# A change to a kernel

A Trainium2 kernel in raw Bass. Each change is traced through the code before it is run; then its result is given, and at the end why.

## The inputs

From the reference program:

~~~python
kernel_name = 'mk_xattn_ffn_d2_seqx_r8_188b6d'
~~~

The reference program's inputs, by name, type and shape:

~~~text
x: float32 [4, 256, 256]
itok_BxS_13_99985: int32 [4, 256]
ctx_2048: float32 [4, 256, 256]
L0_ffn_Wq: float32 [256, 256]
L0_ffn_Wk: float32 [256, 256]
L0_ffn_Wv: float32 [256, 256]
L0_ffn_Wo: float32 [256, 256]
L0_ffn_w_ln1: float32 [256]
L0_ffn_w_ln2: float32 [256]
L0_ffn_Wr: float32 [8, 256]
L0_ffn_Wg: float32 [8, 512, 256]
L0_ffn_Wu: float32 [8, 512, 256]
L0_ffn_Wd: float32 [8, 256, 512]
L1_xattn_w: float32 [256]
L1_xattn_u: float32 [256]
L1_ffn_w1: float32 [1024, 256]
L1_ffn_w2: float32 [256, 1024]
~~~

## The kernel

This version passes the check below. Parts that the changes do not touch are left out, as marked.

~~~python
import concourse.bass as bass
from concourse import mybir
from contextlib import ExitStack
def mixed_block_kernel(nc, x, ids, ctx_t, wqkv_t, wo_t, wr_t, wexp, ln1, ln2, decay, decay_row, bonus, w1_t, w2_t, out):
    F = mybir.dt.float32
    R = mybir.dt.float32r
    BF = mybir.dt.bfloat16
    I32 = mybir.dt.int32
    U32 = mybir.dt.uint32
    ALU = mybir.AluOpType
    ACT = mybir.ActivationFunctionType
    AX = mybir.AxisListType.X
    P = 128
    D = 256
    KC = D // P
    N = x.shape[0]
    NT = N // P
    B = 4
    S = N // B
    TB = S // P
    NE_A = ctx_t.shape[1]
    H = 16
    HD = D // H
    NE = wexp.shape[0]
    INTER = 512
    IC = INTER // P
    WE = wexp.shape[2]
# ... lines 28 to 31 left out
    EPS = 1e-5
# ... lines 33 to 35 left out
    with ctx:
        base = ctx.enter_context(ExitStack())
        def sb(scope, name, shape, dt=F):
            return scope.enter_context(nc.sbuf_tensor(name, shape, dt))
        def sem(name):
            return ctx.enter_context(nc.semaphore(name))
        x_sb = sb(base, "x_sb", [P, NT, D])
        res = sb(base, "res", [P, NT, D])
        ctx_sb = sb(base, "ctx_sb", [P, KC, NE_A * D])
        h_t = sb(base, "h_t", [P, KC, N])
        wqkv = sb(base, "wqkv", [P, KC, 3 * D])
        wo = sb(base, "wo", [P, KC, D])
        wr = sb(base, "wr", [P, KC, NE])
        w1q = sb(base, "w1q", [P, KC, F1], BF)
        w2q = sb(base, "w2q", [P, FC, D], BF)
        ident = sb(base, "ident", [P, P])
# ... lines 52 to 62 left out
        ln2_row = sb(base, "ln2_row", [P, D])
# ... lines 64 to 66 left out
        t_row = sb(base, "t_row", [KC, KC, S])
        w_neg = sb(base, "w_neg", [P, KC])
        e_bias = sb(base, "e_bias", [P, KC])
        ids_sb = sb(base, "ids_sb", [P, NT], I32)
# ... lines 71 to 82 stand in the diff
        gate = sb(base, "gate", [P, 4, NT])
        sel_f = sb(base, "sel_f", [P, 2, NT])
# ... lines 85 to 104 left out
        slot_tok = sb(base, "slot_tok", [P, NSE], I32)
        wabs = sb(base, "wabs", [P, 2])
# ... lines 107 to 112 stand in the diff
        scope_p = ExitStack()
        ring_hi = sb(scope_p, "ring_hi", [P, RING * WE - H // 2 * S])
        q_pack2 = sb(scope_p, "q_pack2", [P, H // 2, S], R)
# ... lines 116 to 129 left out
        a_u = sb(scope_a, "a_u", [P, 2, D])
        a_sig = sb(scope_a, "a_sig", [P, 2, D])
        a_act = sb(scope_a, "a_act", [P, 2, D])
        a_acthi = sb(scope_a, "a_acthi", [P, 2, KC, P], R)
# ... lines 134 to 146 left out
        rden = sb(scope_b, "rden", [P, 2, H])
        if CLEAR > 0:
            clear = sb(scope_b, "clear", [P, CLEAR])
        q_pack0 = sb(scope_b, "q_pack0", [P, H // 2, S], R)
# ... lines 151 to 160 stand in the diff
        ho_t = sb(scope_e, "ho_t", [P, 2, KC, P])
        x2_n = sb(scope_e, "x2_n", [P, 2, D])
        x2_t = sb(scope_e, "x2_t", [P, 2, KC, P])
# ... lines 164 to 199 left out
        bank = [ctx.enter_context(nc.psum_tensor(f"bank{i}", [P, 512], F)) for i in range(8)]
        qk_dram = nc.dram_tensor("qk_dram", (B, 2, 2, P, KC * S), F, kind="Internal").ap()
# ... lines 202 to 210 left out
        consts = sem("consts")
# ... lines 212 to 214 left out
        stats_in = [sem(f"stats_in{i}") for i in range(5)]
        rstd_in = [sem(f"rstd_in{i}") for i in range(5)]
# ... lines 217 to 220 left out
        w_scale_in = sem("w_scale_in")
# ... lines 222 to 228 left out
        a_u_in = sem("a_u_in")
        a_sig_in = sem("a_sig_in")
        a_act_in = sem("a_act_in")
        a_tr2 = sem("a_tr2")
        a_hi2_in = sem("a_hi2_in")
        a_lo2_in = sem("a_lo2_in")
        a_down = sem("a_down")
# ... lines 236 to 240 left out
        b_xn = sem("b_xn")
# ... lines 242 to 245 left out
        b_lo = sem("b_lo")
        parts_out = [sem(f"parts_out{b}") for b in range(B)]
        pack_in = [sem(f"pack_in{b}") for b in range(B)]
        pack_ones = sem("pack_ones")
        b_v = sem("b_v")
        b_vaug = sem("b_vaug")
        s_done = sem("s_done")
        max_done = sem("max_done")
        nm_tr = sem("nm_tr")
        nm_row = sem("nm_row")
# ... lines 256 to 260 left out
        o_copied = sem("o_copied")
        ep_ot = sem("ep_ot")
        ep_h = sem("ep_h")
        ep_ht = sem("ep_ht")
        ep_htc = sem("ep_htc")
        ep_wo = sem("ep_wo")
        ep_xn = sem("ep_xn")
        ep_xt = sem("ep_xt")
        ep_xtc = sem("ep_xtc")
        ep_lg = sem("ep_lg")
        ep_lgc = sem("ep_lgc")
        x12_in = sem("x12_in")
        xn_out = [sem(f"xn_out{i}") for i in range(2)]
# ... lines 274 to 319 left out
        d_out = sem("d_out")
        out_done = [sem(f"out_done{i}") for i in range(2)]
# ... lines 322 to 354 stand in the diff
        KEY_BANK = [4, 5, 7, 3]
        EXP_BANK = [6, 2, 6, 2]
# ... lines 357 to 362 left out
        def _(sp):
            xv = x.rearrange("(i p) d -> p i d", p=P)
            sp.dma_start(x_sb[:, 0:2, :], xv[:, 0:2, :]).then_inc(in_x[0], 16)
            sp.dma_start(ctx_sb[:, :, :], ctx_t.rearrange("(k p) e f -> p k (e f)", p=P)).then_inc(in_ctx, 16)
            sp.dma_start(ids_sb[:, :], ids).then_inc(in_small, 16)
            sp.dma_start(x_sb[:, 2:NT, :], xv[:, 2:NT, :]).then_inc(in_x[1], 16)
            for dst, src in ((ln1_sb, ln1), (ln2_row, ln2.to_broadcast([P, D])), (decay_sb, decay), (w_row, decay_row), (bonus_sb, bonus)):
                sp.dma_start(dst[:, :], src).then_inc(in_small, 16)
# ... lines 371 to 380 left out
            def load_pack(b):
# ... lines 382 to 386 left out
                for qk, pack, order in ((0, q_pack, (0, 1, 0)), (1, k_pack, (0, 0, 1))):
                    for odd in range(2):
                        for c, part in enumerate(order):
                            r0 = 64 * odd + HD * c
                            src = qk_dram[b, qk, part].rearrange("(o d c) (k n) -> o d (c k) n", o=2, d=HD, k=KC)[odd]
                            sp.dma_start(pack[b][r0:r0 + HD, :, :].bitcast(F), src).then_inc(pack_in[b], 16)
            def store_parts(b):
                for qk in range(2):
                    sp.wait_ge(b_lo, 2 * b + qk + 1)
                    sp.dma_start(qk_dram[b, qk].rearrange("l p (k n) -> p l k n", k=KC),
                                 qk_parts[:, qk, :, :, :].bitcast(F)).then_inc(parts_out[b], 16)
            def store_max(b):
                sp.wait_ge(nm_row, b + 1)
                for odd in range(2):
                    r0 = 64 * odd + 3 * HD
                    sp.dma_start(q_pack[b][r0:r0 + 1, :, :].bitcast(F), negmax_t[odd:H:2, :].bitcast(F)).then_inc(nm_in[b], 16)
            def store_x2(i):
                sp.wait_ge(ep_xn, i + 1)
                sp.dma_start(xn_dram[i * P:(i + 1) * P, :], x2_n[:, i % 2, :]).then_inc(xn_out[i % 2], 16)
            store_parts(0)
            load_pack(0)
# ... lines 408 to 416 stand in the diff
            for i in range(TB):
                store_x2(i)
# ... lines 419 to 421 left out
            sp.wait_ge(st_done, 3 * H)
# ... lines 423 to 436 left out
        def _(pool):
            g = nc.gpsimd
            chain = [0]
            def link(ins):
                chain[0] += 1
                ins.then_inc(pool_chain, 1)
                pool.wait_ge(pool_chain, chain[0])
# ... lines 444 to 450 stand in the diff
                            base=0, pattern=[[-1, P]], channel_multiplier=1).then_inc(consts, 1)
            for i in range(2):
                rsqrt(0, i).then_inc(rstd_in[0], 1)
# ... lines 454 to 460 left out
            for i in range(2, NT):
                rsqrt(0, i).then_inc(rstd_in[0], 1)
# ... lines 463 to 482 left out
            pool.sem_inc(consts, 1)
            for b in range(2):
                g.memset(k_pack[b][:, :, :].bitcast(F), 1.0).then_inc(pack_ones, 1)
            pool.wait_ge(in_attn_w, 48)
            pool.wait_ge(in_small, 96)
            for k in range(KC):
                last = g.tensor_scalar(wqkv[:, k, :], wqkv[:, k, :], ln1_sb[:, k:k + 1], 1.0, ALU.mult, ALU.mult)
            last.then_inc(wqkv_scaled, 1)
            for i in range(NT):
# ... lines 492 to 504 stand in the diff
            for i in range(2):
                g.memset(v_aug[:, i, :, :, :], 1.0).then_inc(pack_ones, 1)
# ... lines 507 to 513 left out
            for m in range(NP + HP):
                if m < NP:
                    for n in (2 * m, 2 * m + 1):
                        pool.wait_ge(exp_done, n + 1)
                        diag = E_sb[:, n % E_RING, :]
                        g.affine_select(out=diag[:, 0:P], in_=diag[:, 0:P], compare_op=ALU.is_ge, fill=0.0,
                                        base=0, pattern=[[1, P]], channel_multiplier=-1)
# ... lines 521 to 531 stand in the diff
            for u in range(2):
                pool.wait_ge(xn_out[u], 16 * (NT // 2))
# ... lines 534 to 541 left out
            pool.wait_ge(stats_in[2], NT)
            for i in range(NT):
                g.tensor_tensor(x_sb[:, i, :], x_sb[:, i, :], res[:, i, :], ALU.add).then_inc(x12_in, 1)
# ... lines 545 to 595 left out
        def _(act):
# ... lines 597 to 611 left out
            def a_shares2(i):
                act.wait_ge(a_down, 2 * i + 1)
                if i >= 2:
                    act.wait_ge(a_x, i - 1)
                for e in range(2):
                    last = a.activation(a_y[:, i % 2, e, :], bank[2][:, e * D:(e + 1) * D], ACT.Copy,
                                        scale=emask[:, e, i:i + 1])
                last.then_inc(a_y01, 1)
            def b_turned(i):
                act.wait_ge(b_tr, i + 1)
                a.activation(h_t[:, :, i * P:(i + 1) * P], bank[6][:, 0:D].rearrange("p (k n) -> p k n", k=KC),
                             ACT.Copy).then_inc(b_ht, 1)
            def b_high(m):
                b, qk = m // 2, m % 2
                act.wait_ge(b_qk, m + 1)
                if b >= 1:
                    act.wait_ge(parts_out[b - 1], 32)
                a.activation(qk_parts[:, qk, 0, :, :], bank[7][:, :].rearrange("p (k n) -> p k n", k=KC),
                             ACT.Copy, scale=(HD ** -0.5 if qk == 0 else 1.0)).then_inc(b_hi, 1)
            a_first(0)
# ... lines 632 to 657 stand in the diff
                    act.wait_ge(av_done, H * (b - 1))
# ... lines 659 to 673 stand in the diff
                    for n in (2 * m, 2 * m + 1):
                        act.wait_ge(st_done, n + 1)
                        if n >= E_RING:
                            act.wait_ge(av_done, n - E_RING + 1)
# ... lines 678 to 699 stand in the diff
                act.wait_ge(m_tr, s + 1)
                if s >= 2:
                    act.wait_ge(m_u, s - 1)
                a.activation(xg_hi[:, s % 2, :, :].rearrange("p k n -> p (k n)"), bank[0][:, 0:D],
                             ACT.Copy).then_inc(m_xhi, 1)
            def m_silu(s):
                act.wait_ge(m_g, s + 1)
                a.activation(sil[:, s % 2, :], bank[1 + s % 2][:, :], ACT.Silu).then_inc(m_sil, 1)
            def m_ahigh(s):
                act.wait_ge(m_at, s + 1)
                a.activation(act_hi[:, s % 2, :, :].rearrange("p k n -> p (k n)"), bank[5][:, :],
                             ACT.Copy).then_inc(m_ahi, 1)
# ... lines 712 to 791 left out
        def _(dve):
            v = nc.vector
            chain = [0]
            def link(ins):
                chain[0] += 1
                ins.then_inc(dve_chain, 1)
                dve.wait_ge(dve_chain, chain[0])
# ... lines 799 to 801 left out
            def normalise(dst, kind, i, src, factor=None):
                return v.tensor_scalar(dst, src, mv[:, kind, i, 0:1],
                                       rs[:, kind, i:i + 1] if factor is None else factor,
                                       ALU.subtract, ALU.mult)
# ... lines 806 to 849 left out
            def a_gate(i):
                dve.wait_ge(a_sig_in, i + 1)
                if i >= 2:
                    dve.wait_ge(a_tr2, i - 1)
                v.tensor_tensor(a_act[:, i % 2, :], a_sig[:, i % 2, :], a_u[:, i % 2, :], ALU.mult)\
                    .then_inc(a_act_in, 1)
            def a_low2(i):
                dve.wait_ge(a_hi2_in, i + 1)
                v.tensor_tensor(a_actlo[:, i % 2, :, :].rearrange("p k n -> p (k n)"), bank[5][:, 0:D],
                                a_acthi[:, i % 2, :, :].rearrange("p k n -> p (k n)").bitcast(F), ALU.subtract)\
                    .then_inc(a_lo2_in, 1)
            def a_others(i):
                dve.wait_ge(a_down, 2 * (i + 1))
                dve.wait_ge(a_y01, i + 1)
                for e in range(2):
                    y = a_y[:, i % 2, e, :]
                    last = v.scalar_tensor_tensor(y, bank[3][:, e * D:(e + 1) * D], emask[:, 2 + e, i:i + 1], y,
                                                  ALU.mult, ALU.add)
                last.then_inc(a_y_in, 1)
            def b_stats(i):
                dve.wait_ge(a_x, i + 1)
# ... lines 871 to 880 stand in the diff
                v.scalar_tensor_tensor(qk_parts[:, qk, 1, :, :], bank[7][:, :].rearrange("p (k n) -> p k n", k=KC),
                                       HD ** -0.5 if qk == 0 else 1.0, qk_parts[:, qk, 0, :, :].bitcast(F),
                                       ALU.mult, ALU.subtract).then_inc(b_lo, 1)
            def quantise(step):
                j = step // 3
                raw, dst = ((w1_raw, w1q), (w2_raw, w2q))[j]
                if step % 3 == 0:
                    link(v.tensor_scalar(raw, raw, wscale[:, j:j + 1], MAGIC, ALU.mult, ALU.add))
                elif step % 3 == 1:
                    link(v.tensor_scalar(raw, raw, MAGIC + 1.0, MAGIC - 1.0, ALU.min, ALU.max))
                else:
                    last = v.tensor_scalar(dst[:, :, :].rearrange("p k n -> p (k n)"), raw, MAGIC, None, ALU.subtract)
                    if j == 1:
                        last.then_inc(w_quant, 1)
            def row_max(m):
                b, h = where(m)
# ... lines 897 to 904 stand in the diff
                        out=junk[:, m % 2, t * P:t * P + keys], in0=row_banks(b)[h % 2][:, t * P:t * P + keys],
                        in1=causal[:, 2 * P - keys:2 * P], scale=1.0, scalar=-3e38, op0=ALU.add, op1=ALU.max,
                        accum_out=negmax[:, b % 2, t, h:h + 1])
                last.then_inc(max_done, 1)
            a_low(0)
            a_low(1)
            for i in range(2, 4):
                stats(0, i, x_sb[:, i, :])
# ... lines 913 to 928 stand in the diff
                if i + 1 < NT:
# ... lines 930 to 979 stand in the diff
                piece = slice(e * WE + j * WE // W_PIECES, e * WE + (j + 1) * WE // W_PIECES)
                link(v.tensor_copy(we_hi[:, piece], we_lo[:, piece].bitcast(F)))
                low = v.tensor_tensor(we_lo[:, piece], we_lo[:, piece].bitcast(F), we_hi[:, piece].bitcast(F),
                                      ALU.subtract)
# ... lines 984 to 1004 stand in the diff
            link(last)
# ... lines 1006 to 1009 left out
            v.tensor_tensor(picked[:, 0:NT, :], onehot[:, 0, :, :], onehot[:, 1, :, :], ALU.add).then_inc(picked_in, 1)
# ... lines 1011 to 1162 left out
        def _(pe):
            t_ = nc.tensor
# ... lines 1165 to 1168 left out
            def transpose_d(dst, src, chunks=KC, idt=None):
                for k in range(chunks):
                    last = t_.transpose(dst[:, k * P:(k + 1) * P], src[:, k * P:(k + 1) * P],
                                        ident[:, :] if idt is None else idt)
                return last
# ... lines 1174 to 1193 left out
            def a_middle(i):
                pe.wait_ge(a_act_in, i + 1)
                if i >= 1:
                    pe.wait_ge(a_lo2_in, i)
                transpose_d(bank[5], a_act[:, i % 2, :]).then_inc(a_tr2, 1)
            def a_lower(i, c):
                pe.wait_ge(a_lo2_in, i + 1)
                if i >= 1:
                    pe.wait_ge(a_y01 if c == 0 else a_y_in, i)
                a_product(i, c, a_acthi, a_actlo, bank[2 + c][:, :]).then_inc(a_down, 1)
            def b_turn(i):
                pe.wait_ge(b_xn, i + 1)
                if i >= 1:
                    pe.wait_ge(b_ht, i)
                transpose_d(bank[6], xn_b[:, i % 2, :]).then_inc(b_tr, 1)
            def b_product(n):
                b, qk = n // 2, n % 2
                if n == 0:
                    pe.wait_ge(wqkv_scaled, 1)
                    pe.wait_ge(w_scale_in, 1)
                else:
                    pe.wait_ge(b_lo, n)
                pe.wait_ge(b_ht, TB * (b + 1))
                for m in range(KC):
                    for k in range(KC):
                        last = t_.matmul(bank[7][:, m * S:(m + 1) * S],
# ... lines 1220 to 1274 stand in the diff
                pe.wait_ge(max_done, H * (b + 1))
                for t in range(TB):
                    last = t_.transpose(row_banks(b)[0][0:H, t * P:(t + 1) * P], negmax[:, b % 2, t, :], ident[:, :])
                last.then_inc(nm_tr, 1)
            def heads_of(r):
                b, j = r // HP, r % HP
                return b, j, [slice(64 * odd, 64 * odd + 3 * HD) for odd in range(2)]
            def score_row_pair(r):
# ... lines 1283 to 1294 stand in the diff
                            last.then_inc(s_done, 1)
            def score_col_pair(r):
# ... lines 1297 to 1308 left out
            def weighted_values(g):
                b = 4 * g // H
# ... lines 1311 to 1319 stand in the diff
                        r = slice(32 * (n % 4), 32 * (n % 4) + 32)
                        E = E_sb[:, n % E_RING, :]
                        if half == 0:
                            t_.matmul(dst[r, 0:S], v_aug[:, b % 2, 0, h, :], E[:, 0:S], start=True, stop=False)
# ... lines 1324 to 1390 stand in the diff
            for i in range(NT):
                reps = NT - i
                last = t_.matmul(bank[1][:, (i + 1) * NE:(NT + 1) * NE].rearrange("p (i e) -> p i e", i=reps),
# ... lines 1394 to 1462 left out
            def c_keys(i):
                b, tt = i // TB, i % TB
                dst = keys_of(b)
# ... lines 1466 to 1472 left out
            def c_result(i):
# ... lines 1474 to 1480 left out
                for j, (st, now) in enumerate(((q_st, e_now), (p_st, e_v))):
                    for k in range(KC):
                        dst = bank[i % 2][:, (1 - j) * D + k * P:(1 - j) * D + (k + 1) * P]
# ... lines 1484 to 1537 left out
def kernel(**inputs):
# ... lines 1539 to 1543 left out
    P, D = 128, 256
    x = arr("x")
    wg, wu, wd = arr("L0_ffn_Wg"), arr("L0_ffn_Wu"), arr("L0_ffn_Wd")
    NE, INTER = wg.shape[0], wg.shape[1]
# ... lines 1548 to 1550 left out
    heads, hd = 16, 16
    chunk, part = np.divmod(np.arange(D), P)
    odd_dim, jj = np.divmod(part, heads // 4)
    odd, dim = np.divmod(odd_dim, hd)
# ... lines 1555 to 1583 left out
~~~

## The check

Each version is built for the chip and then run in the instruction-level simulator with its race detector on. The run must end, and the outputs must be finite and agree with the reference within bounds. A version can fail by a data race, a semaphore race, a deadlock, NaN or inf, wrong values, a read of memory that it has not written, or a refusal by the build. The simulator fills memory that was never written with NaN and refuses most reads of bytes that still belong to an earlier tile.

## Change 1, to the kernel above

~~~diff
--- before.py
+++ after.py
@@ -71,12 +71,12 @@
         ids_f = sb(base, "ids_f", [P, NT])
         ge = sb(base, "ge", [P, 3, NT])
         emask = sb(base, "emask", [P, NE_A, NT])
-        neghalf = sb(base, "neghalf", [P, 1])
+        neghalf = sb(base, "neghalf", [P, 2])
         stat6 = sb(base, "stat6", [P, 2, 6])
         mv = sb(base, "mv", [P, 5, NT, 2])
         rs = sb(base, "rs", [P, 5, NT])
         rs_tmp = sb(base, "rs_tmp", [P, 5, NT, 3])
-        rs_qkv = sb(base, "rs_qkv", [P, NT])
+        rs_b = sb(base, "rs_b", [P, NT, 2])
         logit = sb(base, "logit", [P, NT, NE])
         top8 = sb(base, "top8", [P, NT, 8])
         top8i = sb(base, "top8i", [P, NT, 8], U32)
@@ -107,6 +107,10 @@
         wmean = sb(base, "wmean", [P, 2])
         wscale = sb(base, "wscale", [P, 2])
         YB = 4
+        scope_q = ExitStack()
+        qk_parts = sb(scope_q, "qk_parts", [P, 2, 2, KC, S], R)
+        xn_b = sb(scope_q, "xn_b", [P, 2, D])
+        scope_q.close()
         yc = sb(base, "yc", [P, YB, 2, D])
         hc = sb(base, "hc", [P, 2, D])
         RING = 3
@@ -151,10 +155,6 @@
         k_pack0 = sb(scope_b, "k_pack0", [P, H // 2, S], R)
         q_pack = (q_pack0, q_pack2, q_pack1, q_pack0)
         k_pack = (k_pack0, k_pack2, k_pack1, k_pack0)
-        scope_q = ExitStack()
-        qk_parts = sb(scope_q, "qk_parts", [P, 2, 2, KC, S], R)
-        xn_b = sb(scope_q, "xn_b", [P, 2, D])
-        scope_q.close()
         scope_e = ExitStack()
         o_t = sb(scope_e, "o_t", [P, H // 4, S])
         h_tok = sb(scope_e, "h_tok", [P, 2, D])
@@ -322,33 +322,22 @@
         block = ctx.enter_context(nc.Block())
         NP = B * H // 2
         HP = H // 2
-        ROWS = [[8, 9], [10], [11, 12], [13], [14, 15], [16], [17, 18], [19], [20, 21], [22], [23], [],
-                [24, 25], [26], [27, 28], [29], [30, 31]] + [[]] * (NP + HP - 17)
-        NM_AT = {5: 1, 11: 2, 17: 3}
-        FIRST_HEADS = [0] * NT + [3, 6, 9, 12, H]
+        LEAD = 12
+        NM_AT = {(b + 1) * HP - LEAD: b for b in range(1, B)}
+        P_AT = {1: 6, 3: 7}
+        QUANT_AT = 2
         W_PIECES = 4
-        V_AT = 1
-        QUANT_AT = 3
         SPLIT_AT = [2 * HP, 3 * HP]
-        EP_OT = [1, 2]
-        EP_HT = [2, 3]
-        EP_WO = [3, 4]
-        EP_RMS = [4, 5]
-        EP_XT = [5, 6]
-        EP_LG = [6, 7]
-        def ep_banks(i):
-            return (bank[2], bank[3]) if i == NT - 1 else (bank[0], bank[1])
-        def x2_bank(i):
-            return ep_banks(i)[i % 2]
+        EP_OT, EP_HT, EP_WO, EP_RMS, EP_XT, EP_LG = 1, 2, 3, 4, 5, 6
+        V_AT = 4
+        EP_X, EP_Y, EP_Z = 0, 1, 7
         def row_banks(b):
             return bank[0:2] if b == 0 else bank[2:4]
-        def first_heads(i):
-            return range(FIRST_HEADS[i], FIRST_HEADS[i + 1])
         def where(n):
             return n // H, n % H
-        def ep_tiles(m, at):
+        def ep_batch(m, at):
             b, hp = m // HP, m % HP
-            return [(b - 1) * TB + t for t in range(TB) if b >= 1 and hp == at[t]]
+            return b - 1 if b >= 1 and hp == at else None
         def quad_at(m):
             g = m // 2 - 1
             return g if m % 2 == 0 and 0 <= g < NP // 2 else None
@@ -408,9 +397,9 @@
             store_parts(1)
             load_pack(1)
             store_parts(2)
-            store_parts(3)
             store_max(0)
             load_pack(2)
+            store_parts(3)
             store_max(1)
             load_pack(3)
             store_max(2)
@@ -444,7 +433,7 @@
             def rsqrt(kind, i):
                 pool.wait_ge(stats_in[kind], i + 1)
                 link(g.tensor_scalar(rs_tmp[:, kind, i, 0:1], mv[:, kind, i, 1:2], EPS, 1.0, ALU.add, ALU.mult))
-                return g.tensor_tensor(rs[:, kind, i:i + 1], rs_tmp[:, kind, i, 0:1], neghalf[:, :], ALU.pow)
+                return g.tensor_tensor(rs[:, kind, i:i + 1], rs_tmp[:, kind, i, 0:1], neghalf[:, 0:1], ALU.pow)
             link(g.memset(neghalf[:, :], -0.5))
             link(g.memset(ident[:, :], 0.0))
             g.affine_select(out=ident[:, :], in_=ident[:, :], compare_op=ALU.not_equal, fill=1.0,
@@ -492,13 +481,10 @@
                 pool.wait_ge(a_y_in, i + 1)
                 link(g.tensor_tensor(x_sb[:, i, :], x_sb[:, i, :], a_y[:, i % 2, 0, :], ALU.add))
                 g.tensor_tensor(x_sb[:, i, :], x_sb[:, i, :], a_y[:, i % 2, 1, :], ALU.add).then_inc(a_x, 1)
-                link(rsqrt(1, i))
-                link(g.tensor_tensor(rs_tmp[:, 1, i, 1:2], rs[:, 1, i:i + 1], rs[:, 1, i:i + 1], ALU.mult))
-                link(g.tensor_tensor(rs_tmp[:, 1, i, 1:2], rs_tmp[:, 1, i, 1:2], mv[:, 1, i, 1:2], ALU.mult))
-                link(g.tensor_scalar(rs_tmp[:, 1, i, 1:2], rs_tmp[:, 1, i, 1:2], EPS, 1.0, ALU.add, ALU.mult))
-                link(g.tensor_tensor(rs_tmp[:, 1, i, 2:3], rs_tmp[:, 1, i, 1:2], neghalf[:, :], ALU.pow))
-                g.tensor_tensor(rs_qkv[:, i:i + 1], rs[:, 1, i:i + 1], rs_tmp[:, 1, i, 2:3], ALU.mult)\
-                    .then_inc(rstd_in[1], 1)
+                pool.wait_ge(stats_in[1], i + 1)
+                g.tensor_scalar(rs_tmp[:, 1, i, 0:1], mv[:, 1, i, 1:2], EPS, 1.0, ALU.add, ALU.mult)
+                link(g.tensor_scalar(rs_tmp[:, 1, i, 1:2], mv[:, 1, i, 1:2], 1.0 + EPS, EPS * EPS, ALU.mult, ALU.add))
+                g.tensor_tensor(rs_b[:, i, :], rs_tmp[:, 1, i, 0:2], neghalf[:, :], ALU.pow).then_inc(rstd_in[1], 1)
             pool.wait_ge(a_down, 2 * NT)
             pool.wait_ge(stats_in[1], NT)
             g.memset(k_pack[2][:, :, :].bitcast(F), 1.0).then_inc(pack_ones, 1)
@@ -521,11 +507,12 @@
                         g.affine_select(out=diag[:, 2 * P:3 * P], in_=diag[:, 2 * P:3 * P], compare_op=ALU.is_ge,
                                         fill=0.0, base=0, pattern=[[1, P]], channel_multiplier=-1)\
                             .then_inc(mask_done, 1)
-                for i in ep_tiles(m, EP_WO):
-                    pool.wait_ge(stats_in[2], i + 1)
-                    link(g.tensor_scalar(rs_tmp[:, 2, i, 1:2], rs_tmp[:, 2, i, 1:2], EPS, 1.0, ALU.add, ALU.mult))
-                    g.tensor_tensor(rs[:, 2, i:i + 1], rs_tmp[:, 2, i, 1:2], neghalf[:, :], ALU.pow)\
-                        .then_inc(rstd_in[2], 1)
+                bt = ep_batch(m, EP_WO)
+                if bt is not None:
+                    tiles = slice(bt * TB, (bt + 1) * TB)
+                    pool.wait_ge(stats_in[2], TB * (bt + 1))
+                    link(g.tensor_scalar(rs_tmp[:, 2, tiles, 1], rs_tmp[:, 2, tiles, 1], EPS, 1.0, ALU.add, ALU.mult))
+                    g.tensor_tensor(rs[:, 2, tiles], rs_tmp[:, 2, tiles, 1], neghalf[:, :], ALU.pow).then_inc(rstd_in[2], 1)
             pool.wait_ge(st_done, B * H)
             split_expert(RING - 1)
             pool.wait_ge(route_tok, 1)
@@ -632,26 +619,27 @@
             a_first(1)
             act.wait_ge(emask_in, 1)
             a_share(0)
-            for i in range(NT + 4):
-                if i < NT:
-                    act.wait_ge(a_u_in, i + 1)
-                    a.activation(a_sig[:, i % 2, :], a_u[:, i % 2, :], ACT.Silu).then_inc(a_sig_in, 1)
+            for i in range(NT):
+                act.wait_ge(a_u_in, i + 1)
+                a.activation(a_sig[:, i % 2, :], a_u[:, i % 2, :], ACT.Silu).then_inc(a_sig_in, 1)
                 if i >= 4:
                     b_high(i - 4)
-                if i < NT:
-                    act.wait_ge(a_tr2, i + 1)
-                    if i >= 2:
-                        act.wait_ge(a_down, 2 * (i - 1))
-                    a.activation(a_acthi[:, i % 2, :, :].rearrange("p k n -> p (k n)"), bank[5][:, 0:D],
-                                 ACT.Copy).then_inc(a_hi2_in, 1)
+                act.wait_ge(a_tr2, i + 1)
+                if i >= 2:
+                    act.wait_ge(a_down, 2 * (i - 1))
+                a.activation(a_acthi[:, i % 2, :, :].rearrange("p k n -> p (k n)"), bank[5][:, 0:D],
+                             ACT.Copy).then_inc(a_hi2_in, 1)
                 if i + 1 < NT:
                     a_share(i + 1)
                 if i + 2 < NT:
                     a_first(i + 2)
-                if i < NT:
-                    a_shares2(i)
-                if 2 <= i < NT + 2:
+                a_shares2(i)
+                if i >= 2:
                     b_turned(i - 2)
+            b_high(4)
+            b_turned(6)
+            b_high(5)
+            b_turned(7)
             def v_copy(b):
                 act.wait_ge(b_v, b + 1)
                 if b >= 2:
@@ -659,15 +647,13 @@
                 if b < 2:
                     act.wait_ge(pack_ones, 5)
                 a.activation(v_aug[:, b % 2, :, :, 0:HD],
-                             bank[1][:, :].rearrange("p (t h d) -> p t h d", t=TB, h=H), ACT.Copy).then_inc(b_vaug, 1)
+                             bank[EP_X][:, :].rearrange("p (t h d) -> p t h d", t=TB, h=H), ACT.Copy).then_inc(b_vaug, 1)
             def nm_copy(b):
                 act.wait_ge(nm_tr, b + 1)
                 if b >= 1:
                     act.wait_ge(nm_in[b - 1], 32)
                 a.activation(negmax_t[:, :], row_banks(b)[0][0:H, 0:S], ACT.Copy, scale=-1.0).then_inc(nm_row, 1)
-            v_copy(0)
             nm_copy(0)
-            act.wait_ge(parts_out[B - 1], 32)
             for m in range(NP + HP):
                 b, hp = m // HP, m % HP
                 if m < NP:
@@ -678,22 +664,28 @@
                         a.activation(E_sb[:, n % E_RING, :], bank[4 + n % 2][:, 0:3 * P], ACT.Exp).then_inc(exp_done, 1)
                 if m in NM_AT:
                     nm_copy(NM_AT[m])
+                if m in P_AT:
+                    b_high(P_AT[m])
+                bt = ep_batch(m, EP_HT)
+                if bt is not None:
+                    act.wait_ge(ep_ht, bt + 1)
+                    a.activation(ho_t[:, :, :, :].rearrange("p t k n -> p (t k n)"), bank[EP_Z][:, :], ACT.Copy)\
+                        .then_inc(ep_htc, 1)
+                bt = ep_batch(m, EP_XT)
+                if bt is not None:
+                    act.wait_ge(ep_xt, bt + 1)
+                    a.activation(x2_t[:, :, :, :].rearrange("p t k n -> p (t k n)"), bank[EP_Y][:, :], ACT.Copy)\
+                        .then_inc(ep_xtc, 1)
+                if m == 0:
+                    v_copy(0)
+                if hp == V_AT and b + 1 < B:
+                    v_copy(b + 1)
                 gidx = quad_at(m)
                 if gidx is not None:
                     act.wait_ge(av_done, 4 * (gidx + 1))
                     if gidx >= 4:
-                        act.wait_ge(ep_ot, TB * (gidx // 4))
-                    a.activation(o_t[:, gidx % 4, :], bank[6 + gidx % 2][:, 0:S], ACT.Copy).then_inc(o_copied, 1)
-                if hp == V_AT and b + 1 < B:
-                    v_copy(b + 1)
-                for i in ep_tiles(m, EP_HT):
-                    act.wait_ge(ep_ht, i + 1)
-                    a.activation(ho_t[:, i % TB, :, :], ep_banks(i)[1][:, 0:D].rearrange("p (k n) -> p k n", k=KC),
-                                 ACT.Copy).then_inc(ep_htc, 1)
-                for i in ep_tiles(m, EP_XT):
-                    act.wait_ge(ep_xt, i + 1)
-                    a.activation(x2_t[:, i % TB, :, :], x2_bank(i)[:, 0:D].rearrange("p (k n) -> p k n", k=KC),
-                                 ACT.Copy).then_inc(ep_xtc, 1)
+                        act.wait_ge(ep_ot, gidx // 4)
+                    a.activation(o_t[:, gidx % 4, :], bank[6][:, 0:S], ACT.Copy).then_inc(o_copied, 1)
             act.wait_ge(gate_d, 1)
             a.activation(gate[:, 1, :], gate[:, 0, :], ACT.Exp).then_inc(gate_e, 1)
             def m_xhigh(s):
@@ -871,10 +863,10 @@
                 stats(1, i, x_sb[:, i, :])
             def b_norm(i):
                 dve.wait_ge(rstd_in[1], i + 1)
-                normalise(res[:, i, :], 1, i, x_sb[:, i, :])
+                normalise(res[:, i, :], 1, i, x_sb[:, i, :], rs_b[:, i, 0:1])
                 if i >= 2:
                     dve.wait_ge(b_tr, i - 1)
-                normalise(xn_b[:, i % 2, :], 1, i, x_sb[:, i, :], rs_qkv[:, i:i + 1]).then_inc(b_xn, 1)
+                normalise(xn_b[:, i % 2, :], 1, i, x_sb[:, i, :], rs_b[:, i, 1:2]).then_inc(b_xn, 1)
             def b_low(m):
                 qk = m % 2
                 dve.wait_ge(b_hi, m + 1)
@@ -897,8 +889,6 @@
                 dve.wait_ge(s_done, m + 1)
                 if h == 0 and b >= 2:
                     dve.wait_ge(nm_tr, b - 1)
-                if h == 0 and b >= 1:
-                    dve.wait_ge(nm_row, b)
                 for t in range(TB):
                     keys = (t + 1) * P
                     last = v.tensor_tensor_reduce(
@@ -913,16 +903,14 @@
             a_select(0)
             for i in range(4, NT):
                 stats(0, i, x_sb[:, i, :])
-            for i in range(NT + 4):
-                if i < NT:
-                    a_gate(i)
+            for i in range(NT):
+                a_gate(i)
                 if i + 2 < NT:
                     a_norm(i + 2)
-                if 1 <= i <= NT:
+                if i >= 1:
                     a_others(i - 1)
-                if i < NT:
-                    a_low2(i)
-                if 2 <= i < NT + 2:
+                a_low2(i)
+                if i >= 2:
                     b_norm(i - 2)
                 if i >= 4:
                     b_low(i - 4)
@@ -930,50 +918,79 @@
                     a_select(i + 1)
                 if i + 2 < NT:
                     a_low(i + 2)
-                if 1 <= i <= NT:
+                if i >= 1:
                     b_stats(i - 1)
-                if i == NT:
-                    dve.wait_ge(consts, 2)
-                for m in first_heads(i):
-                    row_max(m)
                 if i == 1:
                     dve.wait_ge(in_ffn_w, 32)
                     v.tensor_reduce(wabs[:, 0:1], w1_raw, AX, ALU.add, apply_absolute_value=True)
                     v.tensor_reduce(wabs[:, 1:2], w2_raw, AX, ALU.add, apply_absolute_value=True).then_inc(w_abs_in, 1)
-                if 0 <= i - QUANT_AT < 6:
-                    quantise(i - QUANT_AT)
                 if i == 2:
                     dve.wait_ge(w_tot, 1)
                     link(v.tensor_scalar(wmean[:, :], bank[7][:, 0:2], 1.0 / (F1 * D), EPS, ALU.mult, ALU.max))
                     v.reciprocal(wscale[:, :], wmean[:, :]).then_inc(w_scale_in, 1)
-            def ep_norm(i):
-                t = i % TB
-                dve.wait_ge(ep_ot, i + 1)
-                o = ep_banks(i)[0][:, :].rearrange("p (h c) -> p h c", h=H)
-                link(v.reciprocal(rden[:, t, :], o[:, :, HD]))
-                if i >= 2:
-                    dve.wait_ge(ep_ht, i - 1)
-                v.tensor_tensor(h_tok[:, t, :].rearrange("p (h d) -> p h d", h=H), o[:, :, 0:HD],
-                                rden[:, t, :].unsqueeze(2).to_broadcast([P, H, HD]), ALU.mult).then_inc(ep_h, 1)
-            def ep_add(i):
-                dve.wait_ge(ep_wo, i + 1)
-                link(v.tensor_tensor(res[:, i, :], ep_banks(i)[1][:, D:2 * D], res[:, i, :], ALU.add))
-                link(v.bn_stats(stat6[:, i % 2, :], res[:, i, :]))
-                link(v.bn_aggr(mv[:, 2, i, :], stat6[:, i % 2, :]))
-                v.scalar_tensor_tensor(rs_tmp[:, 2, i, 1:2], mv[:, 2, i, 0:1], mv[:, 2, i, 0:1], mv[:, 2, i, 1:2],
-                                       ALU.mult, ALU.add).then_inc(stats_in[2], 1)
-            def ep_rms(i):
-                dve.wait_ge(rstd_in[2], i + 1)
-                if i >= 2:
-                    dve.wait_ge(ep_xt, i - 1)
-                    dve.wait_ge(xn_out[i % 2], 16 * (i // 2))
-                v.scalar_tensor_tensor(x2_n[:, i % 2, :], res[:, i, :], rs[:, 2, i:i + 1], ln2_row[:, :],
-                                       ALU.mult, ALU.mult).then_inc(ep_xn, 1)
-            def ep_top(i):
-                dve.wait_ge(ep_lg, i + 1)
-                link(v.tensor_copy(logit[:, i, :], x2_bank(i)[:, D:D + NE]))
-                link(v.max(top8[:, i, :], logit[:, i, :]))
-                v.max_index(top8i[:, i, :], top8[:, i, :], logit[:, i, :]).then_inc(ep_lgc, 1)
+                if 0 <= i - QUANT_AT < 3:
+                    if i == QUANT_AT:
+                        dve.wait_ge(w_scale_in, 1)
+                    for step in range(2 * (i - QUANT_AT), 2 * (i - QUANT_AT) + 2):
+                        quantise(step)
+            def row_pair(r):
+                for n in (2 * r, 2 * r + 1):
+                    row_max(n)
+            a_others(7)
+            dve.wait_ge(consts, 2)
+            row_pair(0)
+            b_low(4)
+            b_norm(6)
+            b_stats(7)
+            row_pair(1)
+            row_pair(2)
+            b_low(5)
+            row_pair(3)
+            b_norm(7)
+            for r in range(4, LEAD):
+                row_pair(r)
+            def ep_norm(bt):
+                dve.wait_ge(ep_ot, bt + 1)
+                for t, src in enumerate((bank[EP_X], bank[EP_Y])):
+                    o = src[:, :].rearrange("p (h c) -> p h c", h=H)
+                    last = v.reciprocal(rden[:, t, :], o[:, :, HD])
+                link(last)
+                for t, src in enumerate((bank[EP_X], bank[EP_Y])):
+                    o = src[:, :].rearrange("p (h c) -> p h c", h=H)
+                    v.tensor_tensor(h_tok[:, t, :].rearrange("p (h d) -> p h d", h=H), o[:, :, 0:HD],
+                                    rden[:, t, :].unsqueeze(2).to_broadcast([P, H, HD]), ALU.mult).then_inc(ep_h, 1)
+            def ep_add(bt):
+                dve.wait_ge(ep_wo, bt + 1)
+                tiles = range(bt * TB, (bt + 1) * TB)
+                both = res[:, bt * TB:(bt + 1) * TB, :].rearrange("p t d -> p (t d)")
+                link(v.tensor_tensor(both, bank[EP_X][:, :], both, ALU.add))
+                for i in tiles:
+                    last = v.bn_stats(stat6[:, i % 2, :], res[:, i, :])
+                link(last)
+                for i in tiles:
+                    last = v.bn_aggr(mv[:, 2, i, :], stat6[:, i % 2, :])
+                link(last)
+                for i in tiles:
+                    v.scalar_tensor_tensor(rs_tmp[:, 2, i, 1:2], mv[:, 2, i, 0:1], mv[:, 2, i, 0:1], mv[:, 2, i, 1:2],
+                                           ALU.mult, ALU.add).then_inc(stats_in[2], 1)
+            def ep_rms(bt):
+                dve.wait_ge(rstd_in[2], bt + 1)
+                for i in range(bt * TB, (bt + 1) * TB):
+                    if bt >= 1:
+                        dve.wait_ge(xn_out[i % 2], 16 * bt)
+                    v.scalar_tensor_tensor(x2_n[:, i % 2, :], res[:, i, :], rs[:, 2, i:i + 1], ln2_row[:, :],
+                                           ALU.mult, ALU.mult).then_inc(ep_xn, 1)
+            def ep_top(bt):
+                dve.wait_ge(ep_lg, bt + 1)
+                tiles = range(bt * TB, (bt + 1) * TB)
+                link(v.tensor_copy(logit[:, bt * TB:(bt + 1) * TB, :].rearrange("p t e -> p (t e)"),
+                                   bank[EP_Z][:, 0:TB * NE]))
+                for i in tiles:
+                    last = v.max(top8[:, i, :], logit[:, i, :])
+                link(last)
+                for i in tiles:
+                    last = v.max_index(top8i[:, i, :], top8[:, i, :], logit[:, i, :])
+                last.then_inc(ep_lgc, 1)
             def split_piece(e, j):
                 if j == 0:
                     dve.wait_ge(in_expert[e], 16)
@@ -984,21 +1001,18 @@
                 if j == W_PIECES - 1:
                     low.then_inc(split_done, 1)
             for m in range(NP + HP):
-                for r in ROWS[m]:
-                    for n in (2 * r, 2 * r + 1):
-                        row_max(n)
-                for i in ep_tiles(m, EP_OT):
-                    ep_norm(i)
-                for i in ep_tiles(m, EP_WO):
-                    ep_add(i)
-                for i in ep_tiles(m, EP_RMS):
-                    ep_rms(i)
-                for i in ep_tiles(m, EP_LG):
-                    ep_top(i)
+                for at, piece in ((EP_OT, ep_norm), (EP_WO, ep_add), (EP_RMS, ep_rms), (EP_LG, ep_top)):
+                    bt = ep_batch(m, at)
+                    if bt is not None:
+                        piece(bt)
+                if m in P_AT:
+                    b_low(P_AT[m])
+                if m + LEAD < NP:
+                    row_pair(m + LEAD)
                 for e, at in enumerate(SPLIT_AT):
                     if 0 <= m - at < W_PIECES:
                         split_piece(e, m - at)
-            dve.wait_ge(ep_lgc, NT)
+            dve.wait_ge(ep_lgc, B)
             v.tensor_tensor(gate[:, 0, :], top8[:, :, 1], top8[:, :, 0], ALU.subtract).then_inc(gate_d, 1)
             for c in range(2):
                 last = v.tensor_copy(sel_f[:, c, :], top8i[:, :, c])
@@ -1220,55 +1234,33 @@
                                          wqkv[:, k, qk * D + m * P:qk * D + (m + 1) * P],
                                          h_t[:, k, b * S:(b + 1) * S], start=(k == 0), stop=(k == KC - 1))
                 last.then_inc(b_qk, 1)
-            def score_rows(m):
-                b, h = where(m)
-                if h == 0:
-                    pe.wait_ge(pack_in[b], 192)
-                if m >= 2:
-                    pe.wait_ge(max_done, m - 1)
-                r = slice(64 * (h % 2), 64 * (h % 2) + 3 * HD)
-                q, k = q_pack[b], k_pack[b]
-                dst = row_banks(b)[h % 2]
-                for t in range(TB):
-                    last = t_.matmul(dst[:, t * P:t * P + (t + 1) * P], q[r, h // 2, t * P:(t + 1) * P],
-                                     k[r, h // 2, 0:(t + 1) * P], start=True, stop=True)
-                last.then_inc(s_done, 1)
             a_first(0)
             a_first(1)
             for c in range(2):
                 a_upper(0, c)
-            for i in range(NT + 4):
+            for i in range(NT):
                 if i + 1 < NT:
                     a_upper(i + 1, 0)
-                if i < NT:
-                    a_middle(i)
+                a_middle(i)
                 if i + 1 < NT:
                     a_upper(i + 1, 1)
-                if i < NT:
-                    a_lower(i, 0)
+                a_lower(i, 0)
                 if i + 2 < NT:
                     a_first(i + 2)
-                if 2 <= i < NT + 2:
+                if i >= 2:
                     b_turn(i - 2)
-                if i < NT:
-                    a_lower(i, 1)
+                a_lower(i, 1)
                 if i == 2:
                     pe.wait_ge(w_abs_in, 1)
                     pe.wait_ge(consts, 2)
                     t_.matmul(bank[7][:, 0:2], ones_f[:, :], wabs[:, :], start=True, stop=True).then_inc(w_tot, 1)
-                heads = first_heads(i)
-                if i == NT - 1:
-                    pe.wait_ge(a_u_in, NT)
-                for m in heads[:2]:
-                    score_rows(m)
-                if 3 <= i < NT + 3:
+                if i >= 3:
                     b_product(i - 3)
-                for m in heads[2:]:
-                    score_rows(m)
+            pe.wait_ge(a_u_in, NT)
             def v_proj(b):
                 for t in range(TB):
                     for k in range(KC):
-                        last = t_.matmul(bank[1][:, t * D:(t + 1) * D], h_t[:, k, b * S + t * P:b * S + (t + 1) * P],
+                        last = t_.matmul(bank[EP_X][:, t * D:(t + 1) * D], h_t[:, k, b * S + t * P:b * S + (t + 1) * P],
                                          wqkv[:, k, 2 * D:3 * D], start=(k == 0), stop=(k == KC - 1))
                 last.then_inc(b_v, 1)
             def max_rows(b):
@@ -1283,12 +1275,14 @@
                 b, j, parts = heads_of(r)
                 if j == 0:
                     pe.wait_ge(pack_in[b], 192)
-                    pe.wait_ge(nm_row, b)
-                pe.wait_ge(max_done, 2 * r)
+                    if b >= 2:
+                        pe.wait_ge(nm_row, b)
+                if r >= 1:
+                    pe.wait_ge(max_done, 2 * r)
                 q, k = q_pack[b], k_pack[b]
                 for t in range(TB):
                     for odd in range(2):
-                        last = t_.matmul(bank[2 + odd][:, t * P:t * P + (t + 1) * P],
+                        last = t_.matmul(row_banks(b)[odd][:, t * P:t * P + (t + 1) * P],
                                          q[parts[odd], j, t * P:(t + 1) * P], k[parts[odd], j, 0:(t + 1) * P],
                                          start=True, stop=True)
                         if t == TB - 1:
@@ -1311,9 +1305,9 @@
                 pe.wait_ge(mask_done, 4 * g + 4)
                 if g % 4 == 0:
                     pe.wait_ge(b_vaug, b + 1)
-                if g >= 2:
-                    pe.wait_ge(o_copied, g - 1)
-                dst = bank[6 + g % 2]
+                if g >= 1:
+                    pe.wait_ge(o_copied, g)
+                dst = bank[6]
                 for half in range(TB):
                     for n in range(4 * g, 4 * g + 4):
                         h = n % H
@@ -1324,67 +1318,81 @@
                         else:
                             t_.matmul(dst[r, P:S], v_aug[:, b % 2, 1, h, :], E[:, S:S + P], start=False, stop=True)\
                                 .then_inc(av_done, 1)
-            pe.wait_ge(b_lo, 2 * B)
-            pe.wait_ge(max_done, H)
-            v_proj(0)
+            def ep_turn_o(bt):
+                pe.wait_ge(o_copied, 4 * (bt + 1))
+                pe.wait_ge(b_vaug, min(bt + 2, B))
+                if bt >= 1:
+                    pe.wait_ge(ep_xtc, bt)
+                for t in range(TB):
+                    for gr in range(H // 4):
+                        last = t_.transpose(bank[(EP_X, EP_Y)[t]][:, gr * P:(gr + 1) * P], o_t[:, gr, t * P:(t + 1) * P],
+                                            ident[:, :])
+                last.then_inc(ep_ot, 1)
+            def ep_turn_h(bt):
+                pe.wait_ge(ep_h, TB * (bt + 1))
+                if bt >= 1:
+                    pe.wait_ge(ep_lgc, bt)
+                for t in range(TB):
+                    last = transpose_d(bank[EP_Z][:, t * D:(t + 1) * D], h_tok[:, t, :])
+                last.then_inc(ep_ht, 1)
+            def ep_out(bt):
+                pe.wait_ge(ep_htc, bt + 1)
+                for t in range(TB):
+                    for k in range(KC):
+                        last = t_.matmul(bank[EP_X][:, t * D:(t + 1) * D], ho_t[:, t, k, :], wo[:, k, :],
+                                         start=(k == 0), stop=(k == KC - 1))
+                last.then_inc(ep_wo, 1)
+            def ep_turn_x(bt):
+                pe.wait_ge(ep_xn, TB * (bt + 1))
+                for t in range(TB):
+                    last = transpose_d(bank[EP_Y][:, t * D:(t + 1) * D], x2_n[:, t, :])
+                last.then_inc(ep_xt, 1)
+            def ep_logits(bt):
+                pe.wait_ge(ep_xtc, bt + 1)
+                for t in range(TB):
+                    for k in range(KC):
+                        last = t_.matmul(bank[EP_Z][:, t * NE:(t + 1) * NE], x2_t[:, t, k, :], wr[:, k, :],
+                                         start=(k == 0), stop=(k == KC - 1))
+                last.then_inc(ep_lg, 1)
+            score_row_pair(0)
+            score_row_pair(1)
+            b_product(5)
+            score_row_pair(2)
+            b_turn(6)
+            score_row_pair(3)
+            score_row_pair(4)
+            b_turn(7)
+            for r in range(5, HP):
+                score_row_pair(r)
             max_rows(0)
-            pe.wait_ge(b_vaug, 1)
+            for r in range(HP, LEAD):
+                score_row_pair(r)
             for m in range(NP + HP):
                 b, hp = m // HP, m % HP
                 if m < NP:
                     score_col_pair(m)
                 if m in NM_AT:
                     max_rows(NM_AT[m])
-                for r in ROWS[m][:1]:
-                    score_row_pair(r)
+                if m in P_AT:
+                    b_product(P_AT[m])
+                for at, piece in ((EP_OT, ep_turn_o), (EP_HT, ep_turn_h), (EP_WO, ep_out), (EP_XT, ep_turn_x),
+                                  (EP_LG, ep_logits)):
+                    bt = ep_batch(m, at)
+                    if bt is not None:
+                        piece(bt)
+                if m == 0:
+                    pe.wait_ge(nm_row, 1)
+                    v_proj(0)
                 if hp == V_AT and b + 1 < B:
                     pe.wait_ge(b_vaug, b + 1)
-                    if b >= 2:
-                        pe.wait_ge(ep_lgc, TB * (b - 1))
+                    if b >= 1:
+                        pe.wait_ge(stats_in[2], TB * b)
                     v_proj(b + 1)
-                for i in ep_tiles(m, EP_OT):
-                    t = i % TB
-                    pe.wait_ge(o_copied, 4 * b)
-                    if 1 <= i < NT - 1:
-                        pe.wait_ge(ep_h, i)
-                    if 2 <= i < NT - 1:
-                        pe.wait_ge(ep_lgc, i if t == 0 else i - 1)
-                    for gr in range(H // 4):
-                        last = t_.transpose(ep_banks(i)[0][:, gr * P:(gr + 1) * P], o_t[:, gr, t * P:(t + 1) * P],
-                                            ident[:, :])
-                    last.then_inc(ep_ot, 1)
-                for i in ep_tiles(m, EP_WO):
-                    t = i % TB
-                    pe.wait_ge(ep_htc, i + 1)
-                    for k in range(KC):
-                        last = t_.matmul(ep_banks(i)[1][:, D:2 * D], ho_t[:, t, k, :], wo[:, k, :],
-                                         start=(k == 0), stop=(k == KC - 1))
-                    last.then_inc(ep_wo, 1)
-                for i in ep_tiles(m, EP_HT):
-                    t = i % TB
-                    pe.wait_ge(ep_h, i + 1)
-                    if 1 <= i < NT - 1:
-                        pe.wait_ge(stats_in[2], i)
-                    pe.wait_ge(b_vaug, min(b + 2, B))
-                    transpose_d(ep_banks(i)[1], h_tok[:, t, :]).then_inc(ep_ht, 1)
-                for i in ep_tiles(m, EP_LG):
-                    t = i % TB
-                    pe.wait_ge(ep_xtc, i + 1)
-                    for k in range(KC):
-                        last = t_.matmul(x2_bank(i)[:, D:D + NE], x2_t[:, t, k, :], wr[:, k, :],
-                                         start=(k == 0), stop=(k == KC - 1))
-                    last.then_inc(ep_lg, 1)
-                for i in ep_tiles(m, EP_XT):
-                    t = i % TB
-                    pe.wait_ge(ep_xn, i + 1)
-                    pe.wait_ge(ep_h, b * TB)
-                    pe.wait_ge(stats_in[2], i + 1)
-                    transpose_d(x2_bank(i), x2_n[:, i % 2, :]).then_inc(ep_xt, 1)
+                if m + LEAD < NP:
+                    score_row_pair(m + LEAD)
                 gidx = quad_at(m)
                 if gidx is not None:
                     weighted_values(gidx)
-                for r in ROWS[m][1:]:
-                    score_row_pair(r)
             pe.wait_ge(picked_in, 1)
             flat = picked[:, :, :].rearrange("p i e -> p (i e)")
             t_.matmul(bank[1][:, 0:(NT + 1) * NE], earlier[:, :], flat, start=True, stop=False)
~~~

### Trace

1. The hunks in order.
- SBUF names: `neghalf` becomes [P,2], `rs_qkv` becomes `rs_b` [P,NT,2], and `scope_q` (`qk_parts`, `xn_b`) moves from before `scope_e` to before `yc`.
- Constants: LEAD=12, NM_AT={4:1, 12:2, 20:3}, P_AT={1:6, 3:7}, QUANT_AT=2, V_AT=4, epilogue banks 0, 1, 7.
- SP: `store_parts(3)` moves after `load_pack(2)`.
- Pool: a new two-column rsqrt for kind 1, and a batched rsqrt for kind 2.
- ACT: loop cut to NT with a tail; `v_copy`, epilogue copies and `b_high(6/7)` inside the main loop; `parts_out[B-1]` wait removed; `o_t` read from bank 6 only.
- DVE: `rs_b` factors, the `nm_row` wait removed from `row_max`, quantise two steps per trip, batched epilogue.
- PE: `score_rows` removed, a new lead-in of row pairs, batched epilogue, bank 6 only for weighted values.

2. Does the moved `scope_q` overlay live bytes? `qk_parts` is 2·2·2·256·4 = 8192 bytes and `yc` is 4·2·256·4 = 8192. `xn_b` and `hc` are 2048 each. The pairs coincide exactly. The users of `yc` and `hc` are left out. `o_t` no longer shares bytes with `qk_parts`, so the removed ACT wait on `parts_out[B-1]` loses its visible purpose. The base grows by about 36 bytes; no total can be formed.

3. Is the new rsqrt the same value? Before: rs·(rs²·var+EPS)^-½, with rs²=1/(var+EPS). The product is (var+EPS(var+EPS))^-½ = (var(1+EPS)+EPS²)^-½, exactly column 1. Column 0 is (var+EPS)^-½. The link sits on the second `tensor_scalar`. Each Q7 core serves its own 16 partitions and takes its shares in turn, so both columns of a partition are written by one core before the pow. Shapes [P,2] agree. `b_norm` reads `rs_b` after `rstd_in[1]`. This closes.

4. Is `quantise` early? At i=2 the reciprocal increments `w_scale_in`, and DVE waits for 1 before steps 0,1; i=3 does 2,3; i=4 does 4,5. Raw steps are linked. Fine.

5. Can the lead-in deadlock? The loops leave `b_product(4)`, `b_turn(5)`, `b_low(3)`, `b_norm(5)` done.
- PE: rows 0, 1, `b_product(5)` (`b_lo`≥5, `b_ht`≥6), row 2, `b_turn(6)`, rows 3, 4, `b_turn(7)`, rows 5-7.
- DVE: `a_others(7)`, row 0, `b_low(4)`, `b_norm(6)`, `b_stats(7)`, rows 1, 2, `b_low(5)`, row 3, `b_norm(7)`.
- ACT: `b_high(4)`, `b_turned(6)`, `b_high(5)`, `b_turned(7)`.
Row 1 needs `max_done` 2 from row 0. `b_product(5)` needs `b_low(4)`, which follows row 0 on DVE. `b_low(5)` needs `b_high(5)`, which needs `b_turn(6)`, which needs `b_xn` 7 from `b_norm(6)`, earlier on DVE. Row 4 needs `max_done` 8, after `b_low(5)`. `b_turn(7)` needs `b_xn` 8 after row 3. Pool supplies `rstd_in[1]` 7 from `b_stats(6)` in the loop and 8 after `b_stats(7)`. No cycle.

6. Bank reuse in the lead-in. Banks 0, 1: `pe.wait_ge(a_u_in, NT)` stays before row 0. Banks 2, 3 at row 8: `max_done` 16 follows `a_others(7)`, which waits `a_y01` 8. Bank 6: `weighted_values(0)` at m=2 follows `b_product(6)` at m=1, whose wait is `b_ht` 8. Bank 0: `v_proj(0)` waits `nm_row` 1. All ordered.

7. SP order: `store_parts(2)` needs `b_lo` 6 (lead-in). `store_max(0)` needs `nm_row` 1, given by `nm_copy(0)` before the ACT loop. `store_parts(3)` needs `b_lo` 8, given at m=3 by `b_low(7)`. Columns of b=0 need only `store_max(0)`, so m=0..3 proceed. `store_max(1)` needs `nm_row` 2 at m=4; its columns start at m=8. `b_high(6)` waits `parts_out[2]`, stored earlier. The body of `load_pack` is partly left out.

8. Row maxima, m=4: `max_rows(1)` needs `max_done` 32, from DVE row 15 at m=3. Row 16 then waits `nm_row` 2, from ACT `nm_copy(1)`, placed after exps 8 and 9. Those need `av_done` 10-E_RING while `weighted_values(1)` stands behind row 16, with `av_done` 4. So E_RING of at least 6 is needed; its definition is left out. The same count holds at m=12: exp 25 needs 26-E_RING against 20. The removed `nm_row` wait in `row_max`: for b=1 the banks and `negmax` half are new; for b≥2 `nm_tr` b-1 covers `negmax` and the PE wait covers the bank.

9. Epilogue batch 0: `ep_turn_o(0)` at m=9 waits `o_copied` 4 (ACT m=8) and `b_vaug` 2. Banks 0, 1 are read by `ep_norm`; `ep_h` rises by 2; `ep_turn_h` writes bank 7. Was bank 7 still being read by `b_low(7)`? That DVE instruction precedes `ep_norm`, and DVE is strict FIFO. `ep_out` (m=11) waits `ep_htc` 1, so bank 0 reads are over. `ep_turn_x` (m=13) writes bank 1 after the same chain. `ep_logits` overwrites bank 7 after `ep_htc`.

10. Middle and last batches. `v_proj(2)` at m=12 writes bank 0 after `stats_in[2]` 2; `ep_turn_o(1)` at m=17 waits `b_vaug` 3 and `ep_xtc` 1. `ep_turn_h(1)` waits `ep_lgc` 1. Last: gidx 15 at m=32 gives `o_copied` 16, and `ep_turn_o(3)` runs at m=33. The last ep step is m=38, inside 40 trips. `stats_in[2]` still totals 8, `xn_out` 64 each, `ep_lgc` 4 with the DVE wait changed to B.

11. Is `x2_n` overwritten too soon, now that `ep_rms` lost its `ep_xt` wait? `xn_out` 16·bt covers the DMA. For PE, `ep_turn_o(bt)` waits `ep_xtc` bt, after `ep_xt` bt, and `ep_norm(bt)` on DVE follows `ep_ot`. `h_tok`, `ho_t` and `x2_t` close likewise, and `o_t` waits `ep_ot` gidx//4.

12. Accumulation: each start in `ep_out` clears bits for bank 0, as the Trainium skill's PSUM page states, but t=0 is finished before t=1 starts, so its data stays. Operands are legal: no GpSimd access to PSUM, one PSUM input per DVE instruction.

13. Every dropped wait checked is replaced by a chain or has lost its purpose. The riskiest new access is `ep_rms` writing `x2_n`, closed for PE by DVE's wait on `ep_ot` in `ep_norm` and for the DMA by `xn_out`. What remains open includes E_RING, the hidden users of `yc` and `hc` and the partly hidden body of `load_pack`; nothing printed shows a fault. The forecast is a pass.

Verdict before the run: it passes the check (chance of passing: 83 in 100).

### Result

The version passed the check. It also gave the right result on a Trainium2 chip.

## Why change 1 passed

A near version deadlocked:

~~~text
DeadlockException: Deadlock detected!
simulate(): machine quiescent with 37 timeline(s) still parked — deadlock:
  core 0 I-1089: parked on SemWait { wait: SyncWait { sync_type: semaphore, id: 167, ant_name: Some("nm_tr"), wait_mode: sem_ge_imm, wait_value: Some(3), wait_reg: None }, receive_overhead_ns: 4 }
  core 0 I-130: parked on SemWait { wait: SyncWait { sync_type: semaphore, id: 168, ant_name: Some("nm_row"), wait_mode: sem_ge_imm, wait_value: Some(2), wait_reg: None }, receive_overhead_ns: 0 }
[cut]
~~~

From that version to this one:

~~~diff
--- before.py
+++ after.py
@@ -324,5 +324,5 @@
         HP = H // 2
         LEAD = 12
-        NM_AT = {HP - LEAD % HP + (b - 2) * HP: b for b in range(1, B)}
+        NM_AT = {(b + 1) * HP - LEAD: b for b in range(1, B)}
         P_AT = {1: 6, 3: 7}
         QUANT_AT = 2
~~~

The easiest place to break is the row-maximum turn, which sits on PE between row pairs. `max_rows(b)` waits `max_done` at `H * (b + 1)`, so all 8 row pairs of head block b must already stand before it. `NM_AT = {(b + 1) * HP - LEAD: b for b in range(1, B)}` gives {4: 1, 12: 2, 20: 3}. The lead-in issues pairs 0 to 11 and each trip m adds pair m + 12 after the turn. Before m=4 the pairs reach 15 (`max_done` 32), before m=12 they reach 23 (48), before m=20 they reach 31 (64): each the exact count needed.

The near version's line gives {-4: 1, 4: 2, 12: 3}. Trip -4 does not exist, so block 1 is never turned. At m=4 PE reaches `max_rows(2)`, which needs 48, while only 32 can arrive: pair 16 stands behind it on PE.

ACT's `nm_copy(2)` then waits `nm_tr` 3, as the message prints. The parked `nm_row` wait for 2 is likely SP's `store_max(1)`, since PE has not reached its own wait for `nm_row` 2, in `score_row_pair(16)`. The message names no engine. The rule is that an engine does not run past an unmet wait to matmuls that stand behind it in program order, so a wait cannot be met by work placed behind it.

The trace in hindsight. The forecast was right. Step 8 decided it: it counts `max_done` 32 from DVE row 15 at m=3 for `max_rows(1)`, which recounts correctly. At m=12 that step tests only E_RING and omits the `max_done` count 48; it also omits the count 64 at m=20. Both hold. Steps 5, 6, 9, 10 and 11 recount as written. Step 2 rested on hidden users of `yc` and `hc`, step 7 on the partly hidden `load_pack`, and step 8 on the hidden E_RING, for which at least 6 is the right bound. The simulator pass settles these three doubts for the simulator; the right result on the chip is a separate observation.

To carry over. When a change computes the trip at which a turn is issued ahead of its use, evaluate the trip formula for every block, check that each key lies in the loop, and compare the increments issued before it with its wait.
